# A change to a kernel

A Trainium2 kernel in raw Bass. Each change is traced through the code before it is run; then its result is given, and at the end why.

## The inputs

From the reference program:

~~~python
kernel_name = 'mk_cond_resid_d4_seqx_r8_958dd9'
~~~

The reference program's inputs, by name, type and shape:

~~~text
x: float32 [128, 32, 256]
itok_B_1_198: int32 [128]
itok_Bx257_0_4111: int32 [128, 257]
itok_B_37_3939: int32 [128]
itok_B_0_6: int32 [128]
itok_B_0_7: int32 [128]
fside_8xS_0: float32 [8, 32]
L0_cond_weights: float32 [200, 32, 32]
L1_cond_Wq: float32 [256, 256]
L1_cond_Wk: float32 [128, 256]
L1_cond_Wv: float32 [128, 256]
L1_cond_Wo: float32 [256, 256]
L1_cond_q_norm_scale: float32 [32]
L1_cond_k_norm_scale: float32 [32]
L1_cond_k_blocks: float32 [4112, 4, 16, 32]
L1_cond_v_blocks: float32 [4112, 4, 16, 32]
L2_cond_W: float32 [256, 256]
L2_cond_A: float32 [8, 16, 256]
L2_cond_Bm: float32 [8, 256, 16]
L2_cond_scalings: float32 [8]
L3_cond_weights: float32 [8, 32, 32]
~~~

## The kernel

This version passes the check below. Parts that the changes do not touch are left out, as marked.

~~~python
import numpy as np
import concourse.bass as bass
from concourse import mybir
from contextlib import ExitStack
F32 = mybir.dt.float32
I32 = mybir.dt.int32
ALU = mybir.AluOpType
ACT = mybir.ActivationFunctionType
AX = mybir.AxisListType
P = 128
B, T, D = 128, 32, 256
ROWS = B * T
BPT = P // T
TILES = ROWS // P
G, GSZ, HD = 4, 2, 32
H = G * GSZ
QK = (H + G) * HD
KV = G * HD
BLK = 16
NBLK = 257
CACHE = 4112
WINDOW = 128
SCALE = 256.0 ** -0.5
EPS = 1e-6
THETA = 10000.0
ROW_G = BLK * HD
ROW_B = G * ROW_G
WS = 3
NW = B * WS
RS = 11
RSP = 12
KEYS = RS * BLK
KC = KEYS // 2
PH = 4
PB = B // PH
PROWS = PB * T
UROWS = PROWS // 2
PAIRS_ALL = ROWS // (2 * P)
OFFS = WINDOW + BLK - 2
BIG = 1 << 20
NEG = -1.0e30
RANK = 16
NAD = P // RANK
TP = NBLK + 15
NP = PB // 2
STEPS = NP + 3
UNIT_AT = NP // 2 + 3
PIECES = {0: (("y", 0),), 1: (("y", 1),), 2: (("lo", 0),), 3: (("x3", 0),), 4: (("l3", 0), ("x3", 1)),
          5: (("l3", 1), ("x3", 2)), 6: (("l3", 2), ("x3", 3)), 7: (("l3", 3),)}
TWO_PI_HI = 6.28125
TWO_PI_LO = float(2 * np.pi - 6.28125)
MAGIC = 12582912.0
PI = float(np.float32(3.1415925))
INV_FREQ = (np.float32(1.0) / np.float32(THETA) ** (np.arange(HD // 2, dtype=np.float32) / np.float32(HD // 2))).astype(np.float32)
def build(nc, a):
    ctx = ExitStack()
    with ctx:
        def sb(name, shape, dt=F32):
            return ctx.enter_context(nc.sbuf_tensor(name, shape, dt))
        def sem(name):
            return ctx.enter_context(nc.semaphore(name))
        def dram(name, shape, dt=F32):
            return nc.dram_tensor(name, shape, dt, kind="Internal").ap()
# ... lines 64 to 66 left out
        v_by_block = a["L1_cond_v_blocks"].rearrange("n g o d -> n (g o d)")
# ... lines 68 to 76 left out
        merged_v = dram("merged_v", [NW, ROW_B])
        v_keys = dram("v_keys", [PH, PB, RSP * ROW_B])
        v_keys_by_key = v_keys.rearrange("h b (k e) -> h k b e", e=KV)
        v_keys_by_slot = v_keys.rearrange("h b (u q e) -> h u b q e", u=3, q=4)
        k_slots = dram("k_slots", [2, B * RSP], I32)
        ident = sb("ident", [P, P])
        wqkv = sb("wqkv", [P, 2, 512])
# ... lines 84 to 88 left out
        spare = sb("spare", [P, 1024])
        w3_bd = sb("w3_bd", [P, 8, P])
        b3_all = sb("b3_all", [P, TILES])
        tables = sb("tables", [P, 2, TILES, HD])
# ... lines 93 to 101 left out
        slot_now = sb("slot_now", [P, 2 * 3], I32)
        kv_col = sb("kv_col", [P, 8], I32)
        cols = sb("cols", [P, 16])
        row_idx = sb("row_idx", [P, TILES], I32)
        w_idx = sb("w_idx", [P, WS], I32)
        idx_cols = sb("idx_cols", [P, 4], I32)
        arena = sb("arena", [P, 26112])
        rows_all = arena[:, 0:12288].rearrange("p (j e) -> p j e", j=WS)
        rows_kv = arena[:, 0:12288].rearrange("p (j o n e) -> p j n o e", j=WS, o=BLK, n=2)
        blk_k = arena[:, 12288:18432].rearrange("p (j e) -> p j e", j=WS)
        blk_v = arena[:, 18432:24576].rearrange("p (j e) -> p j e", j=WS)
        k_raw = arena[:, 0:6144].rearrange("p (u g o d) -> p u g o d", u=3, g=G, o=BLK)
        v_raw = [arena[:, at:at + 6144].rearrange("p (u e) -> p u e", u=3) for at in (6144, 0)]
        v_perm = [arena[:, at:at + 6144].rearrange("p (u e) -> p u e", u=3) for at in (17920, 6144)]
        kT = arena[:, 12288:17920].rearrange("p (b k) -> p b k", b=PB)
        vK = arena[:, 17920:26112].rearrange("p (c n d) -> p c n d", c=2, d=HD)
        ring = sb("ring", [P, 8032])
        stage = ring[:, 4608:5632]
        wq_n = stage[:, 0:512].rearrange("p (c n) -> p c n", c=2)
        wk_n = stage[:, 512:768]
        wv_n = stage[:, 768:1024]
        late = arena[:, 20480:22528]
        wo_n = late[:, 0:512].rearrange("p (c n) -> p c n", c=2)
        w_n = late[:, 512:1024].rearrange("p (c n) -> p c n", c=2)
        a_n = late[:, 1024:1280]
        wo_p = late[:, 1536:2048].rearrange("p (c h n) -> p c h n", c=2, h=GSZ)
# ... lines 128 to 161 left out
        n_idx_bc = sb("n_idx_bc", [P, B], I32)
        def cut(at, n):
            return ring[:, at:at + n]
        PAIR = 2 * P
        PAIRS = TILES // 2
# ... lines 167 to 171 left out
        def x1_stores(t, rounds):
            return 16 * len(range(t, rounds, 3))
# ... lines 174 to 196 left out
        PR = 4
# ... lines 198 to 210 left out
        q_heads = qT_ph[:, :, :].rearrange("p a b -> p (a b)")
        oT_ph = small[:, 0:GSZ * PROWS].rearrange("p (h r) -> p h r", h=GSZ)
        low = small[:, GSZ * PROWS:GSZ * PROWS + 512]
        bank = [ctx.enter_context(nc.psum_tensor(f"bank{i}", [P, 512], F32)) for i in range(8)]
        names = """weights_in qkv_in const_in table_in kv_in idx_in w0_gath w3_gath w0_eye w3_eye w0_out w3_out w0_in w3_in b3_in
            w0_clear w3_clear row_const tab_const pool_const ident_ready pool_step wtr_done wtr_moved w_eye dve_pre
            angles_ready act_pre dve_tab keys_out keys_back xt_in0 xt_in1 xt_in2 xt_in3 l0_done x1_ready x1_out0 x1_out1 x1_out2
            kv_done sq_done ms_done sqrt_done v_copied dve_a rows_ready reader_step rows_out
            key_step idx_sent idx_turned idx_ready base_sorted base_out rows_in0 rows_in1 rows_in2 k_spread v_spread
            x1_in0 x1_in1 x1_in2 x1_in3 q_done qsq_done
            qms_done qsqrt_done dve_q q_ready qtr_done qt_ready qt_out0 qt_out1 qt_out2 qt_out3 blk_in0 blk_in2
            merged_k_out merged_v_out slots_out slots_back q_in0 q_in1 x1_unit0 x1_unit1
            k_orig_in k_merged_in v_orig_in v_merged_in v_sorted v_stored v_part0 v_part1 v_part2 v_part3 slots_now k_sorted0 k_sorted1 ktr_done ktr_moved0 ktr_moved1 mask_ready s_done shifted_done exp_done inv_done norm_done pt_done pt_moved av_done
            o_moved0 o_moved1 y_done y_moved lo_done lo_moved x3_done x3_moved l3_done l3_moved out_done0 out_done1
            end_y_done end_y_moved end_lo_done end_lo_moved end_x3_done end_x3_moved0 end_x3_moved1 end_l3_done end_l3_moved0 end_l3_moved1""".split()
        S = {n: sem(n) for n in names}
        END_Y = (bank[5], bank[0])
        END_LO = (bank[6], bank[1])
        END_X3 = (bank[7], bank[2], bank[3], bank[4])
        END_L3 = (bank[5], bank[0], bank[6], bank[1])
        def end_rows(k):
            return slice(UROWS + UROWS // 2 * k, UROWS + UROWS // 2 * (k + 1))
        def end_tile(q):
            return slice(UROWS + P * q, UROWS + P * q + P)
        block = ctx.enter_context(nc.Block())
        def rounds(do, last):
            for r in range(last):
                do(r, r % 4, lambda lo, hi=99: lo <= r < hi)
        def phases(do):
            for ph in range(PH):
                do(ph, ph > 0, ph < PH - 1)
        AV_BANK = (bank[4], bank[7])
        def own_heads(b, g):
            return (oT_ph[HD * g:HD * g + HD, :, (b - 3) * T:(b + 1) * T].rearrange("p h (b t) -> p b h t", b=4),
                    AV_BANK[b // 4 % 2][HD * g:HD * g + HD, :].rearrange("p (b g h t) -> p b g h t", b=4, g=2, h=GSZ)[:, :, g % 2])
# ... lines 246 to 260 left out
        NWT = len(wtr)
        NQKV = 8
        BASE = (0, 2)
        SPREAD_AT = 5
        W3_AT = 6
        WTR_AT = 4
        @block.sync
        def _(sp):
            for dst, src in ((table_i[:, :], a["itok_Bx257_0_4111"]),
                             (kv_col[:, 0:1], a["itok_B_37_3939"].rearrange("(b o) -> b o", o=1))):
                sp.dma_start(dst, src).then_inc(S["table_in"], 16)
            lens = a["itok_B_37_3939"].rearrange("(o b) -> o b", o=1)
            sp.dma_start(kv_bc_i[:, 0, :], lens.broadcast_to([P, B])).then_inc(S["kv_in"], 16)
            for dst, src in ((wq_n, a["L1_cond_Wq"].rearrange("(c p) d -> p c d", p=P)),
                             (wk_n, a["L1_cond_Wk"]), (wv_n, a["L1_cond_Wv"])):
                sp.dma_start(dst, src).then_inc(S["qkv_in"], 16)
            sp.wait_ge(S["dve_tab"], 1)
            sp.dma_start(writer_keys.rearrange("(j b) -> b j", j=WS), wkey, allow_slow_non_contiguous=True).then_inc(S["keys_out"], 16)
            sp.wait_ge(S["keys_out"], 16)
            sp.dma_start(wkey_bc, writer_keys.rearrange("(o w) -> o w", o=1).broadcast_to([P, NW])).then_inc(S["keys_back"], 16)
            def load_rounds(to, r, n):
                sp.dma_start(to, x1_T[:, r:r + n].rearrange("p i c r -> p (i c r)")).then_inc(S[X1_IN[r]], 16)
# ... lines 283 to 314 left out
            def a2(r, s4, on):
                if r in (4, 6):
                    sp.wait_ge(S["q_done"], r - 2)
                    load_rounds(x1q_two[r // 2 - 2], r + 8, 2)
                if r == 3:
                    sp.wait_ge(S["w3_out"], 32)
                    sp.dma_start(b3_all[:, :], b3_by_b.rearrange("(i j) d -> (j d) i", j=BPT), allow_slow_non_contiguous=True).then_inc(S["b3_in"], 16)
                if on(6, PAIRS + 6):
                    here = r - 6
                    sp.wait_ge(S["qt_ready"], r - 5)
                    sp.dma_start(q_T[:, GSZ * PAIR * here:GSZ * PAIR * (here + 1)], qt[here % 4]).then_inc(S[f"qt_out{here % 4}"], 16)
# ... lines 326 to 328 left out
            def load_w3(ph):
                for j in range(BPT):
                    sp.dma_start(w3_bd[T * j:T * j + T, :, T * j:T * j + T],
                                 w3_by_b.rearrange("(i j) (t d) -> j t i d", j=BPT, d=T)[j][:, bass.ds(ph * 8, 8), :]
                                 ).then_inc(S["w3_in"], 16)
            def store(ph, i):
                sp.wait_ge(S["l3_moved"], 8 * ph + i + 1)
                sp.dma_start(out_rows[bass.ds(ph * PROWS + i * P, P), :], o_t[i % 2]).then_inc(S[f"out_done{i % 2}"], 16)
            def load_q(ph, half):
                sp.dma_start(q_heads[:, GSZ * UROWS * half:GSZ * UROWS * (half + 1)],
                             q_T[:, bass.ds(ph * (GSZ * PROWS) + half * (GSZ * UROWS), GSZ * UROWS)]).then_inc(S[f"q_in{half}"], 16)
            def load_x1(ph, half):
                at = (ph * PROWS + half * UROWS) // PAIR
                for c in range(2):
                    sp.dma_start(xT_ph[:, c, half * UROWS:(half + 1) * UROWS].rearrange("p (i r) -> p i r", i=2),
                                 x1_T[:, at:at + 2, c, :]).then_inc(S[f"x1_unit{half}"], 16)
            def load_values(ph, part, c):
                sp.dma_start(vK[0:KC, c, 32 * part:32 * part + 32, :].rearrange("p (b g) d -> p b (g d)", g=G),
                             v_keys_by_key[ph, c * KC:c * KC + KC, 8 * part:8 * part + 8, :]).then_inc(S[f"v_part{part}"], 16)
            def phase(ph, later, more):
                if later:
                    sp.wait_ge(S["x3_done"], 8 * ph - 4)
                    load_x1(ph, 0)
                    sp.wait_ge(S["av_done"], ph * PB)
                    load_values(ph, 2, 0)
                    for i in range(4, 8):
                        store(ph - 1, i)
                        if i < 7:
                            load_values(ph, *((2, 1), (3, 0), (3, 1))[i - 4])
                    sp.wait_ge(S["x3_done"], 8 * ph)
                    load_x1(ph, 1)
                    sp.wait_ge(S["l3_done"], 8 * ph)
                else:
                    for c in range(2):
                        load_values(0, 2, c)
                    load_x1(ph, 0)
                    for c in range(2):
                        load_values(0, 3, c)
                    load_x1(ph, 1)
                    sp.wait_ge(S["w3_clear"], 1)
                load_w3(ph)
                if more:
                    sp.wait_ge(S["s_done"], ph * PB + 25)
                    load_q(ph + 1, 0)
                    sp.wait_ge(S["v_stored"], 16 * 3 * (ph + 2))
                    load_values(ph + 1, 0, 0)
                for i in range(3):
                    store(ph, i)
                    if more:
                        load_values(ph + 1, *((0, 1), (1, 0), (1, 1))[i])
                if more:
                    sp.wait_ge(S["s_done"], ph * PB + PB)
                    load_q(ph + 1, 1)
                store(ph, 3)
            load_q(0, 0)
            sp.wait_ge(S["v_stored"], 16 * 3)
            for c in range(2):
                load_values(0, 0, c)
# ... lines 387 to 397 left out
        def _(pool):
            g = nc.gpsimd
            steps = [0]
            def link(ins):
                ins.then_inc(S["pool_step"], 1)
                steps[0] += 1
                pool.wait_ge(S["pool_step"], steps[0])
            g.iota(iota_row, pattern=[[1, NBLK]], base=0, channel_multiplier=0,
                   allow_small_or_imprecise_dtypes=True).then_inc(S["tab_const"], 1)
            g.memset(small[:, NBLK:TP], 0.0).then_inc(S["tab_const"], 1)
            g.iota(kv_col[:, 1:2], pattern=[[0, 1]], base=0, channel_multiplier=1).then_inc(S["pool_const"], 1)
# ... lines 409 to 421 left out
            g.iota(order_bc, pattern=[[1, WS], [WS, B]], base=1, channel_multiplier=0,
                   allow_small_or_imprecise_dtypes=True).then_inc(S["row_const"], 1)
            g.iota(own_w, pattern=[[1, WS]], base=1, channel_multiplier=WS,
                   allow_small_or_imprecise_dtypes=True).then_inc(S["row_const"], 1)
            g.iota(t_io, pattern=[[1, T]], base=0, channel_multiplier=0,
                   allow_small_or_imprecise_dtypes=True).then_inc(S["row_const"], 1)
            pool.wait_ge(S["dve_tab"], 1)
            pool.wait_ge(S["w0_in"], 16 * 2 * BPT)
# ... lines 430 to 439 left out
            for i, j in enumerate(BASE):
                pool.wait_ge(S[f"blk_in{j}"], 32)
                for n, blk in enumerate((blk_k, blk_v)):
                    g.tensor_copy(rows_kv[:, j, n, :, :].rearrange("p o (g d) -> p o g d", g=G),
                                  blk[:, j, :].rearrange("p (g o d) -> p o g d", g=G, o=BLK)).then_inc(S["base_sorted"], 1)
                pool.wait_ge(S["base_sorted"], 2 * i + 2)
                for to in ((j,), (j, 1))[i]:
                    pool.dma_start(block_rows_by_b[to], rows_all[:, j, :]).then_inc(S["base_out"], 16)
            pool.wait_ge(S["weights_in"], 16 * 5)
            for oc in range(2):
# ... lines 450 to 486 left out
            for j in range(WS):
                pool.wait_ge(S[f"rows_in{j}"], 16)
                g.tensor_copy(blk_v[:, j, :].rearrange("p (g o d) -> p g o d", g=G, o=BLK),
                              rows_kv[:, j, 1, :, :].rearrange("p o (g d) -> p g o d", g=G)).then_inc(S["v_spread"], 1)
                pool.wait_ge(S["v_spread"], j + 1)
                pool.dma_start(merged_v.rearrange("(b j) e -> j b e", j=WS)[j], blk_v[:, j, :]).then_inc(S["merged_v_out"], 16)
            pool.wait_ge(S["slots_back"], 32)
            pool.wait_ge(S["k_spread"], WS)
            def gather_one(dst, src, n, u, done):
                g.indirect_dma_start(dst, None, src, bass.IndirectOffsetOnAxis(ap=slot_now[:, 3 * n + u:3 * n + u + 1], axis=0),
                                     bounds_check=(CACHE, NW)[n] - 1, oob_is_err=False).then_inc(S[done], 16)
            def gather_keys(n, u):
                gather_one(k_raw[:, u].rearrange("p g o d -> p (g o d)"), (k_by_block, merged_k)[n], n, u, ("k_orig_in", "k_merged_in")[n])
            def gather_values(first, n, u):
                gather_one(v_raw[0 if first else 1][:, u], (v_by_block, merged_v)[n], n, u, ("v_orig_in", "v_merged_in")[n])
            def sort_values(ph, u):
                where = 1 if ph else 0
                g.tensor_copy(v_perm[where][:, u].rearrange("p (o g d) -> p g o d", o=BLK, g=G),
                              v_raw[where][:, u].rearrange("p (g o d) -> p g o d", g=G, o=BLK)).then_inc(S["v_sorted"], 1)
                pool.wait_ge(S["v_sorted"], 3 * ph + u + 1)
                pool.dma_start(v_keys_by_slot[ph, u], v_perm[where][:, u]).then_inc(S["v_stored"], 16)
            g.tensor_copy(slot_now[:, :], slot_idx[:, 0, :]).then_inc(S["slots_now"], 1)
            pool.wait_ge(S["slots_now"], 1)
            for u in range(3):
                gather_keys(0, u)
            for u in range(3):
                gather_values(True, 0, u)
            pool.wait_ge(S["k_orig_in"], 16 * 3)
            pool.wait_ge(S["merged_k_out"], 16 * WS)
            for u in range(3):
                gather_keys(1, u)
            pool.wait_ge(S["v_orig_in"], 16 * 3)
            pool.wait_ge(S["merged_v_out"], 16 * WS)
            for u in range(3):
                gather_values(True, 1, u)
            pool.wait_ge(S["v_merged_in"], 16 * 3)
            for u in range(3):
                sort_values(0, u)
            pool.wait_ge(S["qtr_done"], PAIRS)
            def phase(ph, later, more):
                for b in range(PB + 1):
                    if b < PB:
                        if b >= 8:
                            pool.wait_ge(S["shifted_done"], 2 * (ph * PB + b - 7))
                        elif later:
                            pool.wait_ge(S["shifted_done"], 2 * (ph * PB))
                        at = pool.value_load(mask_at[0:1, bass.ds(ph * PB + b, 1)], min_val=0, max_val=OFFS)
                        g.tensor_tensor(masks[b % 8], mask_wide[:, bass.ds(at, KEYS)],
                                        cols[:, 15:16].broadcast_to([P, KEYS]), op=ALU.add).then_inc(S["mask_ready"], 1)
                    if more and b >= 1:
                        if b == 1:
                            for half in range(2):
                                pool.wait_ge(S[f"k_sorted{half}"], 3 * ph + 3)
                            pool.wait_ge(S["v_merged_in"], 16 * 3 * (ph + 1))
                            g.tensor_copy(slot_now[:, :], slot_idx[:, ph + 1, :]).then_inc(S["slots_now"], 1)
                            pool.wait_ge(S["slots_now"], ph + 2)
                        if 4 <= b < 7:
                            gather_values(False, 0, b - 4)
                        if b == 9:
                            pool.wait_ge(S["v_orig_in"], 16 * 3 * (ph + 2))
                        if 9 <= b < 12:
                            gather_values(False, 1, b - 9)
                        if b == 14:
                            pool.wait_ge(S["v_merged_in"], 16 * 3 * (ph + 2))
                            pool.wait_ge(S["v_stored"], 16 * 3 * (ph + 1))
                        if 14 <= b < 17:
                            sort_values(ph + 1, b - 14)
                        if 17 <= b < 20:
                            gather_keys(0, b - 17)
                        if b == 22:
                            pool.wait_ge(S["k_orig_in"], 16 * 3 * (ph + 2))
                        if 22 <= b < 25:
                            gather_keys(1, b - 22)
            phases(phase)
        @block.tensor
        def _(pe):
            mm = nc.tensor.matmul
            pe.wait_ge(S["qkv_in"], 16 * 3)
            pe.wait_ge(S["ident_ready"], 1)
            for n in range(NQKV):
                if n >= 4:
                    pe.wait_ge(S["wtr_moved"], n - 3)
                nc.tensor.transpose(bank[n % 4][:, 0:P], wtr[n][0], ident[:, :]).then_inc(S["wtr_done"], 1)
            pe.wait_ge(S["wtr_moved"], NQKV)
            pe.wait_ge(S["w0_in"], 16 * 2 * BPT)
# ... lines 572 to 606 left out
            def a2(r, s4, on):
                s = s4 % 2
                if on(0, PAIRS):
                    pe.wait_ge(S[X1_IN[r]], 32 if r >= 12 else 16)
                    if on(4):
                        pe.wait_ge(S["dve_q"], 5 * (r - 4) + 2)
# ... lines 613 to 666 left out
            def transpose_keys(ph, u, later):
                if u == 0 and later:
                    pe.wait_ge(S["shifted_done"], 2 * (ph * PB))
                for half in range(2):
                    pe.wait_ge(S[f"k_sorted{half}"], 3 * ph + u + 1)
                for n in range(4 * u, 4 * u + 4):
                    if n >= 2:
                        pe.wait_ge(S[f"ktr_moved{n % 2}"], 6 * ph + n // 2)
                    for o in range(4):
                        last = nc.tensor.transpose(bank[n % 2][:, o * P:o * P + P], k_perm[u % 2][(n % 4) // 2][:, 4 * (n % 2) + o, :], ident[:, :])
                    last.then_inc(S["ktr_done"], 1)
            def phase(ph, later, more):
                for half in range(2):
                    pe.wait_ge(S[f"ktr_moved{half}"], 6 * ph + 6)
                for step in range(STEPS):
                    if step < NP:
                        if step % 8 == 0:
                            pe.wait_ge(S[f"q_in{step // 8}"], 16 * (ph + 1))
                        if step or later:
                            pe.wait_ge(S["shifted_done"], 2 * (ph * PB + 2 * step))
                        for i in range(2):
                            b = 2 * step + i
                            for g in range(G):
                                last = mm(bank[g // 2][64 * (g % 2):64 * (g % 2) + 64, KEYS * i:KEYS * i + KEYS],
                                          q_heads[HD * g:HD * g + HD, 64 * b:64 * b + 64], kT[HD * g:HD * g + HD, b, :],
                                          start=True, stop=True)
                            last.then_inc(S["s_done"], 1)
                    if 0 <= step - 2 < NP:
                        for b in (2 * (step - 2), 2 * (step - 2) + 1):
                            pe.wait_ge(S["norm_done"], 2 * (ph * PB + b + 1))
                            if later or b >= 2:
                                pe.wait_ge(S["pt_moved"], ph * PB + b - 1)
                            for c in range(2):
                                for j in range(2):
                                    last = nc.tensor.transpose(bank[2 + b % 2][0:KC, (2 * c + j) * P:(2 * c + j + 1) * P],
                                                               normed[b % PR][:, j, c * KC:c * KC + KC], ident[:, :])
                            last.then_inc(S["pt_done"], 1)
                    if later and step in PIECES:
                        for piece in PIECES[step]:
                            finish((2 * ph - 1, 1, ph), piece, False)
                    if step - UNIT_AT in PIECES:
                        for piece in PIECES[step - UNIT_AT]:
                            finish((2 * ph, 0, ph + 1), piece, not later)
                    if 0 <= step - 3:
                        for b in (2 * (step - 3), 2 * (step - 3) + 1):
                            pe.wait_ge(S["pt_moved"], ph * PB + b + 1)
                            if b % 8 == 0:
                                pe.wait_ge(S[f"v_part{b // 8}"], 16 * 2 * (ph + 1))
                            if b % 4 == 0 and 8 * ph + b // 4 > 1:
                                for half in range(2):
                                    pe.wait_ge(S[f"o_moved{half}"], 8 * ph + b // 4 - 1)
                            for c in range(2):
                                for j in range(2):
                                    last = mm(AV_BANK[b // 4 % 2][64 * j:64 * j + 64, (b % 4) * P:(b % 4) * P + P],
                                              vK[0:KC, c, b * G + 2 * j:b * G + 2 * j + 2, :].rearrange("p g d -> p (g d)"),
                                              pT[b % 4][0:KC, c * 256 + j * P:c * 256 + j * P + P], start=c == 0, stop=c == 1)
                            last.then_inc(S["av_done"], 1)
                    if more and 0 <= step - NP < 3:
                        transpose_keys(ph + 1, step - NP, True)
            def end_y(k):
                for j in range(2):
                    pe.wait_ge(S[f"o_moved{j}"], (4 * PH - 1 + k) * 2)
                if k == 0:
                    pe.wait_ge(S["l3_moved"], 4 * (2 * PH - 1))
                else:
                    pe.wait_ge(S["shifted_done"], 2 * B)
                for q in range(2):
                    for h in range(GSZ):
                        last = mm(END_Y[k][:, 256 * q:256 * q + 256], woT[:, h, q * P:q * P + P], oT_ph[:, h, end_rows(k)],
                                  start=h == 0, stop=h == GSZ - 1)
                last.then_inc(S["end_y_done"], 1)
            def end_lo(k):
                pe.wait_ge(S["end_y_moved"], k + 1)
                if k == 0:
                    pe.wait_ge(S["x3_moved"], 4 * (2 * PH - 1))
                for c in range(2):
                    last = mm(END_LO[k][:, 0:256], aT[:, c, :], xT_ph[:, c, end_rows(k)], start=c == 0, stop=c == 1)
                last.then_inc(S["end_lo_done"], 1)
            def end_x3(q):
                if q == 1:
                    pe.wait_ge(S["pt_moved"], B)
                for c in range(2):
                    mm(END_X3[q][:, 0:D], xT_ph[:, c, end_tile(q)], wT[:, c, :], start=c == 0, stop=False)
                pe.wait_ge(S["end_lo_moved"], q // 2 + 1)
                mm(END_X3[q][:, 0:D], low[:, q * P:q * P + P], bT[:, :], start=False, stop=True).then_inc(S["end_x3_done"], 1)
            def end_l3(q):
                if q == 0:
                    pe.wait_ge(S["w3_in"], 16 * BPT * PH)
                pe.wait_ge(S[f"end_x3_moved{q % 2}"], q // 2 + 1)
                mm(END_L3[q][:, 0:D], w3_bd[:, 4 + q, :], end_x3_tiles[q], start=True, stop=True).then_inc(S["end_l3_done"], 1)
# ... lines 757 to 772 left out
        def _(dve):
            v = nc.vector
            steps = [0]
            def link(ins):
                ins.then_inc(S["dve_pre"], 1)
                steps[0] += 1
                dve.wait_ge(S["dve_pre"], steps[0])
# ... lines 780 to 859 left out
            def put_gain(n, out_t):
                gain_b = lambda o: gain[:, n, None, o:o + 16].broadcast_to([P, TILES, 16])
                for half in range(2):
                    o, m = 16 * half, 16 - 16 * half
                    for part, at in ((0, o), (1, m)):
                        link(v.tensor_tensor(out_t[:, part, :, o:o + 16], tables[:, part, :, o:o + 16], gain_b(at), op=ALU.mult))
# ... lines 866 to 868 left out
            def read_step(n):
                link(v.tensor_tensor_reduce(out=scrap[:, 0:NBLK], in0=table[:, n:n + NBLK], in1=hot_r, scale=1.0, scalar=0.0,
                                            op0=ALU.mult, op1=ALU.add, accum_out=read_blk[:, n:n + 1]))
            def match_step(n):
                link(v.scalar_tensor_tensor(scrap, wkey_bc, read_blk[:, n:n + 1], order_bc, ALU.is_equal, ALU.mult))
                link(v.tensor_reduce(read_w[:, n:n + 1], scrap, axis=AX.X, op=ALU.max))
            def by_head(t, heads):
                return t[:, 0:2 * heads * HD].rearrange("p (i h d) -> p i h d", i=2, d=HD)
            def scale_heads(ps, heads, rs, chain):
                v.tensor_tensor(by_head(nrm, heads), ps,
                                rs.rearrange("p (i h) -> p i h", i=2)[:, :, :, None].broadcast_to([P, 2, heads, HD]),
                                op=ALU.mult).then_inc(S[chain], 1)
            def rotate_heads(heads, table, at, chain):
                v.tensor_tensor(by_head(rot_c, heads), by_head(nrm, heads),
                                table[:, 0, at, :][:, :, None, :].broadcast_to([P, 2, heads, HD]), op=ALU.mult).then_inc(S[chain], 1)
                for half in range(2):
                    o, m = half * 16, 16 - half * 16
                    v.tensor_tensor(by_head(rot_s, heads)[:, :, :, o:o + 16], by_head(nrm, heads)[:, :, :, m:m + 16],
                                    table[:, 1, at, o:o + 16][:, :, None, :].broadcast_to([P, 2, heads, 16]), op=ALU.mult
                                    ).then_inc(S[chain], 1)
# ... lines 889 to 956 left out
            rounds(a2, PAIRS + 2)
            def finish(w, piece, first):
                unit, half, batch0, turn = w
                r0 = UROWS * half
                what, q = piece
                if what == "y":
                    dve.wait_ge(S[f"x1_unit{half}"], 32 * turn)
                    dve.wait_ge(S["y_done"], 2 * unit + q + 1)
                    v.tensor_tensor(xT_ph[:, q, r0:r0 + UROWS], bank[5 + q][:, :], xT_ph[:, q, r0:r0 + UROWS],
                                    op=ALU.add).then_inc(S["y_moved"], 1)
                elif what == "lo":
                    dve.wait_ge(S["lo_done"], unit + 1)
                    if not first:
                        dve.wait_ge(S["x3_done"], 4 * unit)
                    v.tensor_tensor(low[:, :].rearrange("p (b t) -> p b t", t=T),
                                    bank[5][:, :].rearrange("p (b t) -> p b t", t=T),
                                    adapt[:, bass.ds(batch0, 16)][:, :, None].broadcast_to([P, 16, T]),
                                    op=ALU.mult).then_inc(S["lo_moved"], 1)
            def sort_keys(ph, u, later):
                if u == 0:
                    dve.wait_ge(S["k_merged_in"], 16 * 3 * (ph + 1))
                if u < 2 and later:
                    dve.wait_ge(S["ktr_done"], 12 * ph)
                if u == 2:
                    dve.wait_ge(S["ktr_done"], 12 * ph + 4)
                v.tensor_copy(k_perm[u % 2][0].rearrange("p o (g d) -> p o g d", g=G),
                     k_raw[:, u, :, 0:8, :].rearrange("p g o d -> p o g d")).then_inc(S["k_sorted1"], 1)
            def move_keys(ph, u, later):
                if u == 0 and later:
                    dve.wait_ge(S["s_done"], ph * PB)
                q = 4 if u < 2 else 3
                for o4 in (1, 3):
                    n = 4 * u + o4
                    dve.wait_ge(S["ktr_done"], 12 * ph + n + 1)
                    v.tensor_copy(
                        kT[:, :, u * 64:u * 64 + 16 * q].rearrange("p b (r o) -> p b r o", o=BLK)[:, :, :, 4 * o4:4 * o4 + 4],
                        bank[n % 2][:, :].rearrange("p (o b r) -> p b r o", o=4, r=4)[:, :, 0:q, :]).then_inc(S["ktr_moved1"], 1)
            def phase(ph, later, more):
                for step in range(STEPS + 1):
                    if step < NP:
                        for i in range(2):
                            b = 2 * step + i
                            if i == 0:
                                dve.wait_ge(S["s_done"], ph * PB + b + 2)
                            dve.wait_ge(S["mask_ready"], ph * PB + b + 1)
                            if i == 0 and b >= 4:
                                dve.wait_ge(S["exp_done"], 2 * (ph * PB + b - 2))
                            elif i == 0 and later:
                                dve.wait_ge(S["exp_done"], 2 * (ph * PB))
                            for j in range(2):
                                v.tensor_tensor_reduce(out=shifted[b % 4][:, j, :], in0=bank[j][:, KEYS * i:KEYS * i + KEYS],
                                                       in1=masks[b % 8], scale=-1.0, scalar=3.0e38, op0=ALU.add, op1=ALU.min,
                                                       accum_out=neg_max[:, 2 * b + j:2 * b + j + 1]).then_inc(S["shifted_done"], 1)
                    b = 2 * (step - 4) + 1
                    if b >= 0 and b % 4 == 3:
                        dve.wait_ge(S["av_done"], ph * PB + b + 1)
                        if later:
                            dve.wait_ge(S["y_done"], 4 * ph - 2 + 2 * (b // 16))
                        for g in range(2):
                            last = v.tensor_copy(*own_heads(b, g))
                        last.then_inc(S["o_moved0"], 1)
                    if 0 <= step - 1 < NP:
                        for b in (2 * (step - 1), 2 * (step - 1) + 1):
                            dve.wait_ge(S["exp_done"], 2 * (ph * PB + b + 1))
                            v.reciprocal(p_inv[:, 2 * b:2 * b + 2], p_sum[:, 2 * b:2 * b + 2]).then_inc(S["inv_done"], 1)
                            dve.wait_ge(S["inv_done"], ph * PB + b + 1)
                            if b >= PR:
                                dve.wait_ge(S["pt_done"], ph * PB + b - PR + 1)
                            elif later:
                                dve.wait_ge(S["pt_done"], ph * PB)
                            for j in range(2):
                                v.tensor_scalar(normed[b % PR][:, j, :], probs[b % PR][:, j, :], p_inv[:, 2 * b + j:2 * b + j + 1], 1.0,
                                                ALU.mult, ALU.mult).then_inc(S["norm_done"], 1)
                    if later and step in PIECES:
                        for piece in PIECES[step]:
                            finish((2 * ph - 1, 1, ph * PB - 16, ph), piece, False)
                    if step - UNIT_AT in PIECES:
                        for piece in PIECES[step - UNIT_AT]:
                            finish((2 * ph, 0, ph * PB, ph + 1), piece, not later)
                    if more and 0 <= step - NP + 1 < 3:
                        sort_keys(ph + 1, step - NP + 1, True)
                    if more and 0 <= step - NP < 3:
                        move_keys(ph + 1, step - NP, True)
# ... lines 1040 to 1045 left out
            def end_y(k):
                if k == 0:
                    dve.wait_ge(S["x1_unit1"], 32 * PH)
                dve.wait_ge(S["end_y_done"], k + 1)
                v.tensor_tensor(xT_ph[:, :, end_rows(k)], END_Y[k][:, :].rearrange("p (q r) -> p q r", q=2),
                                xT_ph[:, :, end_rows(k)], op=ALU.add).then_inc(S["end_y_moved"], 1)
            def end_lo(k):
                if k == 0:
                    dve.wait_ge(S["x3_done"], 4 * (2 * PH - 1))
                dve.wait_ge(S["end_lo_done"], k + 1)
                v.tensor_tensor(low[:, 256 * k:256 * k + 256].rearrange("p (b t) -> p b t", t=T),
                                END_LO[k][:, 0:256].rearrange("p (b t) -> p b t", t=T),
                                adapt[:, B - 16 + 8 * k:B - 8 + 8 * k][:, :, None].broadcast_to([P, 8, T]),
                                op=ALU.mult).then_inc(S["end_lo_moved"], 1)
# ... lines 1060 to 1073 left out
        def _(act):
# ... lines 1075 to 1098 left out
            def move_weight(n):
                _, dst, by_head = wtr[n]
                act.wait_ge(S["wtr_done"], n + 1)
                src = bank[n % 4][:, 0:P] if n < NQKV else bank[6 + n % 2][:, 0:P]
                if by_head:
                    s_.activation(dst, src.rearrange("p (g h d) -> p g h d", g=2, h=2), ACT.Copy).then_inc(S["wtr_moved"], 1)
                else:
                    s_.activation(dst, src, ACT.Copy).then_inc(S["wtr_moved"], 1)
            for n in range(NQKV):
                move_weight(n)
            def send_w3():
                act.wait_ge(S["w3_gath"], 32)
                s_.activation(w3_rows[:, 0::T + 1], w3_rows[:, 0::T + 1], ACT.Identity, bias=1.0).then_inc(S["w3_eye"], 1)
                act.wait_ge(S["w3_eye"], 1)
                act.dma_start(w3_by_b, w3_rows).then_inc(S["w3_out"], 16)
                act.dma_start(b3_by_b, b3_rows).then_inc(S["w3_out"], 16)
# ... lines 1115 to 1144 left out
            def spread_keys(j):
                act.wait_ge(S[f"rows_in{j}"], 16)
                s_.activation(blk_k[:, j, :].rearrange("p (g o d) -> p g o d", g=G, o=BLK),
                              rows_kv[:, j, 0, :, :].rearrange("p o (g d) -> p g o d", g=G), ACT.Copy).then_inc(S["k_spread"], 1)
                act.wait_ge(S["k_spread"], j + 1)
                act.dma_start(merged_k.rearrange("(b j) e -> j b e", j=WS)[j], blk_k[:, j, :]).then_inc(S["merged_k_out"], 16)
# ... lines 1151 to 1176 left out
            act.wait_ge(S["b3_in"], 16)
            def finish(w, piece, first):
                unit, q0 = w
                what, q = piece
# ... lines 1181 to 1184 left out
                    s_.activation(x3[q % 2], bank[6][:, 0:D], ACT.Copy).then_inc(S["x3_moved"], 1)
                elif what == "l3":
                    act.wait_ge(S["l3_done"], 4 * unit + q + 1)
                    if q > 1 or not first:
                        act.wait_ge(S[f"out_done{q % 2}"], 32 * unit + 16 * (q // 2))
                    s_.activation(o_t[q % 2], bank[5][:, 0:D], ACT.Identity, bias=b3_all[:, bass.ds(q0 + q, 1)]
                                  ).then_inc(S["l3_moved"], 1)
            def sort_keys(ph, u, later):
                if u == 0:
                    act.wait_ge(S["k_merged_in"], 16 * 3 * (ph + 1))
                if u < 2 and later:
                    act.wait_ge(S["ktr_done"], 12 * ph)
                if u == 2:
                    act.wait_ge(S["ktr_done"], 12 * ph + 4)
                s_.activation(k_perm[u % 2][1].rearrange("p o (g d) -> p o g d", g=G),
                     k_raw[:, u, :, 8:16, :].rearrange("p g o d -> p o g d"), ACT.Copy).then_inc(S["k_sorted0"], 1)
            def move_keys(ph, u, later):
                if u == 0 and later:
                    act.wait_ge(S["s_done"], ph * PB)
                q = 4 if u < 2 else 3
                for o4 in (0, 2):
                    n = 4 * u + o4
                    act.wait_ge(S["ktr_done"], 12 * ph + n + 1)
                    s_.activation(
                        kT[:, :, u * 64:u * 64 + 16 * q].rearrange("p b (r o) -> p b r o", o=BLK)[:, :, :, 4 * o4:4 * o4 + 4],
                        bank[n % 2][:, :].rearrange("p (o b r) -> p b r o", o=4, r=4)[:, :, 0:q, :], ACT.Copy).then_inc(S["ktr_moved0"], 1)
            def phase(ph, later, more):
                for step in range(STEPS + 1):
                    for i in range(2):
                        b = 2 * step + i
                        if b < PB:
                            if b >= PR:
                                act.wait_ge(S["norm_done"], 2 * (ph * PB + b - PR + 1))
                            for j in range(2):
                                act.wait_ge(S["shifted_done"], 2 * (ph * PB + b) + j + 1)
                                s_.activation(probs[b % PR][:, j, :], shifted[b % 4][:, j, :], ACT.Exp, scale=-1.0,
                                              bias=neg_max[:, 2 * b + j:2 * b + j + 1],
                                              accum_out=p_sum[:, 2 * b + j:2 * b + j + 1]).then_inc(S["exp_done"], 1)
                        b = 2 * (step - 2) + i
                        if 0 <= b < PB:
                            act.wait_ge(S["pt_done"], ph * PB + b + 1)
                            if b >= 4:
                                act.wait_ge(S["av_done"], ph * PB + b - 3)
                            elif later:
                                act.wait_ge(S["av_done"], ph * PB)
                            s_.activation(pT[b % 4][0:KC, :], bank[2 + b % 2][0:KC, :], ACT.Copy).then_inc(S["pt_moved"], 1)
                        b = 2 * (step - 4) + 1
                        if i == 0 and b >= 0 and b % 4 == 3:
                            act.wait_ge(S["av_done"], ph * PB + b + 1)
                            if later:
                                act.wait_ge(S["y_done"], 4 * ph - 2 + 2 * (b // 16))
                            for g in range(2, 4):
                                last = s_.activation(*own_heads(b, g), ACT.Copy)
                            last.then_inc(S["o_moved1"], 1)
                    if later and step in PIECES:
                        for piece in PIECES[step]:
                            finish((2 * ph - 1, 8 * ph - 4), piece, False)
                    if step - UNIT_AT in PIECES:
                        for piece in PIECES[step - UNIT_AT]:
                            finish((2 * ph, 8 * ph), piece, not later)
                    if more and 0 <= step - NP + 1 < 3:
                        sort_keys(ph + 1, step - NP + 1, True)
                    if more and 0 <= step - NP < 3:
                        move_keys(ph + 1, step - NP, True)
# ... lines 1249 to 1265 left out
_INS = ["x", "itok_B_1_198", "itok_Bx257_0_4111", "itok_B_37_3939", "itok_B_0_6", "itok_B_0_7", "fside_8xS_0",
# ... lines 1267 to 1269 left out
def kernel(**inputs):
# ... lines 1271 to 1276 left out
    for name in _INS:
        arr = _np.ascontiguousarray(inputs[name])
        arrays[f"in_{name}"] = arr
        aps[name] = nc.dram_tensor(f"in_{name}", arr.shape, _mybir.dt.from_np(arr.dtype), kind="ExternalInput").ap()
    aps["out"] = nc.dram_tensor("out", (B, T, D), _mybir.dt.float32, kind="ExternalOutput").ap()
# ... lines 1282 to 1285 left out
~~~

## The check

Each version is built for the chip and then run in the instruction-level simulator with its race detector on. The run must end, and the outputs must be finite and agree with the reference within bounds. A version can fail by a data race, a semaphore race, a deadlock, NaN or inf, wrong values, a read of memory that it has not written, or a refusal by the build. The simulator fills memory that was never written with NaN and refuses most reads of bytes that still belong to an earlier tile.

## Change 1, to the kernel above

~~~diff
--- before.py
+++ after.py
@@ -111,8 +111,10 @@
         blk_k = arena[:, 12288:18432].rearrange("p (j e) -> p j e", j=WS)
         blk_v = arena[:, 18432:24576].rearrange("p (j e) -> p j e", j=WS)
         k_raw = arena[:, 0:6144].rearrange("p (u g o d) -> p u g o d", u=3, g=G, o=BLK)
-        v_raw = [arena[:, at:at + 6144].rearrange("p (u e) -> p u e", u=3) for at in (6144, 0)]
-        v_perm = [arena[:, at:at + 6144].rearrange("p (u e) -> p u e", u=3) for at in (17920, 6144)]
+        v_raw = arena[:, 6144:12288].rearrange("p (u e) -> p u e", u=3)
+        v_perm0 = arena[:, 17920:24064].rearrange("p (u e) -> p u e", u=3)
+        v_perm_even = tables[:, :, :, :].rearrange("p a i d -> p (a i d)")
+        v_perm_odd = [spare[:, :], wqkv[:, :, :].rearrange("p a b -> p (a b)")]
         kT = arena[:, 12288:17920].rearrange("p (b k) -> p b k", b=PB)
         vK = arena[:, 17920:26112].rearrange("p (c n d) -> p c n d", c=2, d=HD)
         ring = sb("ring", [P, 8032])
@@ -220,7 +222,7 @@
             x1_in0 x1_in1 x1_in2 x1_in3 q_done qsq_done
             qms_done qsqrt_done dve_q q_ready qtr_done qt_ready qt_out0 qt_out1 qt_out2 qt_out3 blk_in0 blk_in2
             merged_k_out merged_v_out slots_out slots_back q_in0 q_in1 x1_unit0 x1_unit1
-            k_orig_in k_merged_in v_orig_in v_merged_in v_sorted v_stored v_part0 v_part1 v_part2 v_part3 slots_now k_sorted0 k_sorted1 ktr_done ktr_moved0 ktr_moved1 mask_ready s_done shifted_done exp_done inv_done norm_done pt_done pt_moved av_done
+            k_orig_in k_merged_in v_orig_in v_merged_in v_sorted v_stored v_stored_even v_part0 v_part1 v_part2 v_part3 slots_now k_sorted0 k_sorted1 ktr_done ktr_moved0 ktr_moved1 mask_ready s_done shifted_done exp_done inv_done norm_done pt_done pt_moved av_done
             o_moved0 o_moved1 y_done y_moved lo_done lo_moved x3_done x3_moved l3_done l3_moved out_done0 out_done1
             end_y_done end_y_moved end_lo_done end_lo_moved end_x3_done end_x3_moved0 end_x3_moved1 end_l3_done end_l3_moved0 end_l3_moved1""".split()
         S = {n: sem(n) for n in names}
@@ -370,7 +372,8 @@
                 if more:
                     sp.wait_ge(S["s_done"], ph * PB + 25)
                     load_q(ph + 1, 0)
-                    sp.wait_ge(S["v_stored"], 16 * 3 * (ph + 2))
+                    sp.wait_ge(S["v_stored_even"], 16 * (ph + 1))
+                    sp.wait_ge(S["v_stored"], 48 * (ph + 2))
                     load_values(ph + 1, 0, 0)
                 for i in range(3):
                     store(ph, i)
@@ -497,20 +500,27 @@
                                      bounds_check=(CACHE, NW)[n] - 1, oob_is_err=False).then_inc(S[done], 16)
             def gather_keys(n, u):
                 gather_one(k_raw[:, u].rearrange("p g o d -> p (g o d)"), (k_by_block, merged_k)[n], n, u, ("k_orig_in", "k_merged_in")[n])
-            def gather_values(first, n, u):
-                gather_one(v_raw[0 if first else 1][:, u], (v_by_block, merged_v)[n], n, u, ("v_orig_in", "v_merged_in")[n])
+            def gather_values(n, u):
+                gather_one(v_raw[:, u], (v_by_block, merged_v)[n], n, u, ("v_orig_in", "v_merged_in")[n])
+            def turn_values(dst, src, lo, hi, count, to, done="v_stored"):
+                g.tensor_copy(dst.rearrange("p (o g d) -> p g o d", o=hi - lo, g=G),
+                              src.rearrange("p (g o d) -> p g o d", g=G, o=BLK)[:, :, lo:hi, :]).then_inc(S["v_sorted"], 1)
+                pool.wait_ge(S["v_sorted"], count)
+                pool.dma_start(to[:, :, KV * lo:KV * hi], dst).then_inc(S[done], 16)
             def sort_values(ph, u):
-                where = 1 if ph else 0
-                g.tensor_copy(v_perm[where][:, u].rearrange("p (o g d) -> p g o d", o=BLK, g=G),
-                              v_raw[where][:, u].rearrange("p (g o d) -> p g o d", g=G, o=BLK)).then_inc(S["v_sorted"], 1)
-                pool.wait_ge(S["v_sorted"], 3 * ph + u + 1)
-                pool.dma_start(v_keys_by_slot[ph, u], v_perm[where][:, u]).then_inc(S["v_stored"], 16)
+                done = 4 * ph - 1
+                to = v_keys_by_slot[ph, u]
+                if u == 1:
+                    for half in range(2):
+                        turn_values(v_perm_odd[half], v_raw[:, u], 8 * half, 8 * half + 8, done + 2 + half, to)
+                else:
+                    turn_values(v_perm_even, v_raw[:, u], 0, BLK, done + 1 + 3 * (u // 2), to, "v_stored" if u else "v_stored_even")
             g.tensor_copy(slot_now[:, :], slot_idx[:, 0, :]).then_inc(S["slots_now"], 1)
             pool.wait_ge(S["slots_now"], 1)
             for u in range(3):
                 gather_keys(0, u)
             for u in range(3):
-                gather_values(True, 0, u)
+                gather_values(0, u)
             pool.wait_ge(S["k_orig_in"], 16 * 3)
             pool.wait_ge(S["merged_k_out"], 16 * WS)
             for u in range(3):
@@ -518,10 +528,10 @@
             pool.wait_ge(S["v_orig_in"], 16 * 3)
             pool.wait_ge(S["merged_v_out"], 16 * WS)
             for u in range(3):
-                gather_values(True, 1, u)
+                gather_values(1, u)
             pool.wait_ge(S["v_merged_in"], 16 * 3)
             for u in range(3):
-                sort_values(0, u)
+                turn_values(v_perm0[:, u], v_raw[:, u], 0, BLK, u + 1, v_keys_by_slot[0, u])
             pool.wait_ge(S["qtr_done"], PAIRS)
             def phase(ph, later, more):
                 for b in range(PB + 1):
@@ -540,23 +550,22 @@
                             pool.wait_ge(S["v_merged_in"], 16 * 3 * (ph + 1))
                             g.tensor_copy(slot_now[:, :], slot_idx[:, ph + 1, :]).then_inc(S["slots_now"], 1)
                             pool.wait_ge(S["slots_now"], ph + 2)
-                        if 4 <= b < 7:
-                            gather_values(False, 0, b - 4)
-                        if b == 9:
+                        if b == 11:
                             pool.wait_ge(S["v_orig_in"], 16 * 3 * (ph + 2))
-                        if 9 <= b < 12:
-                            gather_values(False, 1, b - 9)
                         if b == 14:
+                            pool.wait_ge(S["k_orig_in"], 16 * 3 * (ph + 2))
+                        for n, v0, k0 in ((0, 4, 7), (1, 11, 14)):
+                            if 0 <= b - v0 < 3:
+                                gather_values(n, b - v0)
+                            if 0 <= b - k0 < 3:
+                                gather_keys(n, b - k0)
+                        if b == 19:
                             pool.wait_ge(S["v_merged_in"], 16 * 3 * (ph + 2))
-                            pool.wait_ge(S["v_stored"], 16 * 3 * (ph + 1))
-                        if 14 <= b < 17:
-                            sort_values(ph + 1, b - 14)
-                        if 17 <= b < 20:
-                            gather_keys(0, b - 17)
-                        if b == 22:
-                            pool.wait_ge(S["k_orig_in"], 16 * 3 * (ph + 2))
-                        if 22 <= b < 25:
-                            gather_keys(1, b - 22)
+                            pool.wait_ge(S["ktr_done"], 12 * (ph + 1))
+                        if b == 24:
+                            pool.wait_ge(S["v_stored_even"], 16 * (ph + 1))
+                        if b in (19, 21, 24):
+                            sort_values(ph + 1, (19, 21, 24).index(b))
             phases(phase)
         @block.tensor
         def _(pe):
@@ -977,6 +986,8 @@
                     dve.wait_ge(S["k_merged_in"], 16 * 3 * (ph + 1))
                 if u < 2 and later:
                     dve.wait_ge(S["ktr_done"], 12 * ph)
+                    dve.wait_ge(S["v_stored_even"], 16 * ph)
+                    dve.wait_ge(S["v_stored"], 48 * (ph + 1))
                 if u == 2:
                     dve.wait_ge(S["ktr_done"], 12 * ph + 4)
                 v.tensor_copy(k_perm[u % 2][0].rearrange("p o (g d) -> p o g d", g=G),
@@ -1194,6 +1205,8 @@
                     act.wait_ge(S["k_merged_in"], 16 * 3 * (ph + 1))
                 if u < 2 and later:
                     act.wait_ge(S["ktr_done"], 12 * ph)
+                    act.wait_ge(S["v_stored_even"], 16 * ph)
+                    act.wait_ge(S["v_stored"], 48 * (ph + 1))
                 if u == 2:
                     act.wait_ge(S["ktr_done"], 12 * ph + 4)
                 s_.activation(k_perm[u % 2][1].rearrange("p o (g d) -> p o g d", g=G),
~~~

### Trace

1. The diff, hunk by hunk.
- Views: `v_raw` becomes one view, arena 6144:12288. `v_perm0` is arena 17920:24064. `v_perm_even` is all of `tables`. `v_perm_odd` is `spare` and `wqkv`.
- Names: one new semaphore, `v_stored_even`.
- SP phase: the wait before `load_values(ph + 1, 0, 0)` is split over `v_stored_even` and `v_stored`.
- Pool helpers: `gather_values` loses an argument, `turn_values` is new, and `sort_values` treats u=1 in two halves.
- Pool start: the first sorts call `turn_values` directly.
- Pool phase: gathers move to b=4..6, 7..9, 11..13 and 14..16. Sorts move to b=19, 21 and 24, with a new `ktr_done` wait and an even wait. The `v_stored` wait at b=14 goes.
- DVE and ACT `sort_keys`: two added waits each.

2. Sizes. `tables` is `[P, 2, TILES, HD]` with TILES = 4096/128 = 32, so 2·32·32 = 2048 elements. One value row is `ROW_B` = 4·16·32 = 2048, which matches. `spare` is 1024 and `wqkv` is 2·512 = 1024; a half needs 8·4·32 = 1024. All are F32 SBUF with 128 partitions, legal for a GpSimd copy. No SBUF tensor is added.

3. Does the half slice pick the right axis? The source is viewed `p g o d` and cut `[:, :, lo:hi, :]`, which is the o axis, 8 wide. The destination has `o=hi - lo`, g=4, hence d=32, so shapes agree. In DRAM `to[:, :, KV * lo:KV * hi]` is elements 0:1024 or 1024:2048 of e. The row there is o-major with 128 per key, so key 8 starts at 1024. `to` is [32, 4, 1024] against [128, 1024], the same relation of b, q to partitions as the earlier [32, 4, 2048] store, with the last dim contiguous. Values land where `v_keys_by_key` reads them.

4. `v_sorted` counts. The start gives 1, 2, 3. For ph=1, `done = 4 * ph - 1` = 3: u=0 waits for 4, u=1 for 5 then 6, u=2 for 3+1+3 = 7. For ph=2, done = 7 gives 8, 9, 10, 11. For ph=3, done = 11 gives 12 to 15. Each wait equals the increments issued so far, so each store follows its own copy.

5. `v_stored` counts. The start gives 48. Each later turn adds 32 (u=1) and 16 (u=2) = 48; u=0 adds 16 to `v_stored_even`. During phase ph the totals become 48(ph+2) and 16(ph+1), exactly SP's waits. `sort_keys(ph + 1)` asks for 16(ph+1) and 48(ph+2): for phase 0, 16 and 96; for phase 2, 48 and 192. Every wait is for a full total.

6. Can SP's first `sp.wait_ge(S["v_stored"], 16 * 3)` be filled by a later store? The removed Pool wait at b=14 used to separate them. The first new `v_stored` increment comes from b=21 in phase 0. Pool has passed `shifted_done` ≥ 24 by b=19, so DVE did b=11, which needed `s_done` 12 from PE step 5. PE had by then run AV for b=0 at step 3, behind `v_part0` 32. Those loads were issued by SP after its 48 wait. The ordering exists. In later phases the same `v_part0` chain covers SP. DVE and ACT take their waits before any of the next phase's shifted and exp work, which Pool's b=21 needs.

7. Reuse of `v_raw`. In phase ph gathers start at b=4. The last readers are Pool copies, each followed by its `v_sorted` wait, so none is live. Original rows finish by `v_orig_in` 48(ph+2) at b=11, and only then do merged rows go into the same slots. At b=19 `v_merged_in` 48(ph+2) completes them. In phase 0: 96 and 96.

8. Reuse of `k_raw`. `gather_keys(0)` now starts at b=7. The b=1 waits on both `k_sorted` at 3ph+3 prove that DVE and ACT have read it. `v_raw` no longer overlaps 0:6144, so early key gathers meet no value data. b=14 waits `k_orig_in` 48(ph+2) before the merged gathers. The `range` tests give u = 0, 1, 2 each time.

9. `slot_now`. It is rewritten at b=1 after `k_sorted` (behind `k_merged_in`) and `v_merged_in`. The `*_orig_in` waits came before those gathers. No index read is still in flight.

10. Reuse of `tables`, `spare`, `wqkv`. The `k_perm` definition is left out; its four 1024-element pieces total 4096, the size of these three, and the new waits fit that aliasing. Before the b=19 write Pool waits `ktr_done` 12(ph+1): all 12 groups of transposes of phase ph keys are complete. Back the other way, both writers of `k_perm` wait for both store semaphores. For u=2 the writer is the same engine, already past the u=0 waits. ACT and DVE each carry the wait themselves.

11. Does anything hold the previous store's source at b=19? In phase 1, `tables` may still be read by the u=2 store of phase 0. `ktr_done` 24 follows `k_sorted` of turn 1, and those sorts waited for 96 and 16. So `v_perm_even` and both halves are free. Within one phase, b=24 waits `v_stored_even` 16(ph+1) before u=2 overwrites `tables`; this is a single store per phase on its own semaphore. The Trainium skill (DMA page) warns about two DMAs in flight sharing one semaphore; the split avoids the partial wait here.

12. Earlier users of the three buffers. `tables` is read in rotation by DVE before the phases, and `wqkv` in projections. Pool reaches b=19 only after `shifted_done` 24, later on DVE's and PE's own programs. Direct use of `spare` in a phase cannot be seen in the printed lines.

13. `v_perm0`. Same arena bytes as the old `v_perm[0]`, after the same `merged_v_out` wait; `load_values(0, ...)` into `vK` still follows 48.

14. Deadlock? SP holds before `store(ph, 0)` until Pool's b=24 sort. Pool needs `shifted_done` for 17 batches, and SP has already seen `s_done` 25. DVE may wait for mask 25 until Pool finishes b=24, but Pool there waits, beyond that `shifted_done`, only for a DMA and its own copy. DVE blocks at step 15 in `sort_keys` for stores that need nothing beyond batch 17. ACT is alike. PE's `transpose_keys` comes at step 16, and the `ktr_done` wanted by Pool belongs to the current phase, already done at its start. No cycle.

15. Is `ktr_done` unambiguous at b=19? The next increments need `k_sorted` of turn ph+1, which needs Pool's later stores, so the value stands exactly at 12(ph+1).

16. Weighing. Counts, sizes and both directions of buffer sharing close. The riskiest access is Pool's b=19 copy into `tables`, closed by `pool.wait_ge(S["ktr_done"], 12 * (ph + 1))` together with the store waits in both `sort_keys`. The remaining doubt is an unseen use of `spare`, `wqkv` or arena 6144:12288. The forecast is a pass.

Verdict before the run: it passes the check (chance of passing: 88 in 100).

### Result

The version passed the check. It also gave the right result on a Trainium2 chip.

## Why change 1 passed

A near version failed with a semaphore race:

~~~text
SemaphoreRace: Pool (I-1096) waits for semaphore $191 v_stored >= 64, which can be met by Pool (I-1013) (incremented it to 64) and also by Pool (I-1049) (incremented it to 96): on hardware the wait may pass after either.
~~~

From that version to this one (the hunks that bear on the fault; 3 others are left out):

~~~diff
--- before.py
+++ after.py
@@ -223,5 +223,5 @@
             qms_done qsqrt_done dve_q q_ready qtr_done qt_ready qt_out0 qt_out1 qt_out2 qt_out3 blk_in0 blk_in2
             merged_k_out merged_v_out slots_out slots_back q_in0 q_in1 x1_unit0 x1_unit1
-            k_orig_in k_merged_in v_orig_in v_merged_in v_sorted v_stored v_part0 v_part1 v_part2 v_part3 slots_now k_sorted0 k_sorted1 ktr_done ktr_moved0 ktr_moved1 mask_ready s_done shifted_done exp_done inv_done norm_done pt_done pt_moved av_done
+            k_orig_in k_merged_in v_orig_in v_merged_in v_sorted v_stored v_stored_even v_part0 v_part1 v_part2 v_part3 slots_now k_sorted0 k_sorted1 ktr_done ktr_moved0 ktr_moved1 mask_ready s_done shifted_done exp_done inv_done norm_done pt_done pt_moved av_done
             o_moved0 o_moved1 y_done y_moved lo_done lo_moved x3_done x3_moved l3_done l3_moved out_done0 out_done1
             end_y_done end_y_moved end_lo_done end_lo_moved end_x3_done end_x3_moved0 end_x3_moved1 end_l3_done end_l3_moved0 end_l3_moved1""".split()
@@ -502,9 +503,9 @@
             def gather_values(n, u):
                 gather_one(v_raw[:, u], (v_by_block, merged_v)[n], n, u, ("v_orig_in", "v_merged_in")[n])
-            def turn_values(dst, src, lo, hi, count, to):
+            def turn_values(dst, src, lo, hi, count, to, done="v_stored"):
                 g.tensor_copy(dst.rearrange("p (o g d) -> p g o d", o=hi - lo, g=G),
                               src.rearrange("p (g o d) -> p g o d", g=G, o=BLK)[:, :, lo:hi, :]).then_inc(S["v_sorted"], 1)
                 pool.wait_ge(S["v_sorted"], count)
-                pool.dma_start(to[:, :, KV * lo:KV * hi], dst).then_inc(S["v_stored"], 16)
+                pool.dma_start(to[:, :, KV * lo:KV * hi], dst).then_inc(S[done], 16)
             def sort_values(ph, u):
                 done = 4 * ph - 1
@@ -514,5 +515,5 @@
                         turn_values(v_perm_odd[half], v_raw[:, u], 8 * half, 8 * half + 8, done + 2 + half, to)
                 else:
-                    turn_values(v_perm_even, v_raw[:, u], 0, BLK, done + 1 + 3 * (u // 2), to)
+                    turn_values(v_perm_even, v_raw[:, u], 0, BLK, done + 1 + 3 * (u // 2), to, "v_stored" if u else "v_stored_even")
             g.tensor_copy(slot_now[:, :], slot_idx[:, 0, :]).then_inc(S["slots_now"], 1)
             pool.wait_ge(S["slots_now"], 1)
@@ -563,5 +564,5 @@
                             pool.wait_ge(S["ktr_done"], 12 * (ph + 1))
                         if b == 24:
-                            pool.wait_ge(S["v_stored"], 48 + 64 * ph + 16)
+                            pool.wait_ge(S["v_stored_even"], 16 * (ph + 1))
                         if b in (19, 21, 24):
                             sort_values(ph + 1, (19, 21, 24).index(b))
~~~

The tightest place is the reuse of `v_perm_even`, all of `tables`. Pool copies row u=0 into it at b=19 and stores it, issues two half stores for u=1 at b=21, then overwrites it with u=2 at b=24. The u=0 store must have finished reading by then.

The passing kernel holds the copy with `pool.wait_ge(S["v_stored_even"], 16 * (ph + 1))`. Only the u=0 store raises that semaphore, 16 per turn, so each value has one source.

The near version waited `pool.wait_ge(S["v_stored"], 48 + 64 * ph + 16)`, which is 64 in phase 0. The start leaves 48. The u=0 store takes it to 64 and the halves to 80 and 96. The message names the stores that reach 64 and 96 as both able to meet the wait; likely they are the u=0 store and the second half store.

The deciding rule comes from the message and from the Trainium skill (DMA page): in-flight DMAs sharing a semaphore can fill a partial count with early engine completions, and nothing orders two DMAs across engines. The `done` argument of `turn_values`, with `"v_stored" if u else "v_stored_even"`, separates the counts. The remaining `v_stored` waits ask for full totals such as 96.

The trace in hindsight. The forecast was right. Step 11 decided it: it names the b=24 wait, the single store per phase on its own semaphore, and the partial wait that the split avoids. Step 5 adds that the other store waits ask for full totals, 16 and 96 in phase 0; the recount agrees. Step 10 inferred the `k_perm` aliasing from left-out lines, and step 12 left direct use of `spare` open. The pass shows no race there in the simulator, and the correct chip result agrees, though one right result does not prove ordering.

To carry over. When a change puts several DMAs on one semaphore and reuses one source buffer before all of them are done, check that the reuse wait is for the full total, or on a semaphore that only the store in question raises, or that each increment it does not count is ordered after the wait or after the increments it counts.
